# A change to a kernel

A Trainium2 kernel in raw Bass. Each change is traced through the code before it is run; then its result is given, and at the end why.

## The inputs

From the reference program:

~~~python
kernel_name = 'mk_conv_preact_d4_conv_nhwc128_r2_9071e2'
~~~

The reference program's inputs, by name, type and shape:

~~~text
x: float32 [16, 48, 48, 64]
L0_conv_Wf: float32 [64, 132]
L0_conv_bf: float32 [132]
L0_conv_k0: float32 [3, 3, 1, 64]
L0_conv_k1: float32 [5, 5, 1, 64]
L0_conv_k2: float32 [7, 7, 1, 64]
L0_conv_Wh: float32 [64, 64]
L0_conv_bh: float32 [64]
L0_conv_gamma: float32 [64]
L0_conv_beta: float32 [64]
L0_conv_Wp: float32 [64, 64]
L0_conv_bp: float32 [64]
L1_conv_ln_w: float32 [64]
L1_conv_ln_b: float32 [64]
L1_conv_w1: float32 [512, 64]
L1_conv_w2: float32 [64, 256]
L2_conv_A_kernel: float32 [64, 7, 7]
L2_conv_B_kernel: float32 [64, 7, 7]
L2_conv_gate_A_kernel: float32 [64, 7, 7]
L2_conv_gate_B_kernel: float32 [64, 7, 7]
L2_conv_W_out: float32 [64, 64]
L2_conv_b_out: float32 [64]
L3_conv_kernel: float32 [3, 3, 64, 64]
L3_conv_bias: float32 [64]
L3_conv_offset_w: float32 [3, 3, 64, 18]
L3_conv_offset_b: float32 [18]
~~~

## The kernel

This version passes the check below. Parts that the changes do not touch are left out, as marked.

~~~python
import concourse.bass as bass
from concourse import mybir
from collections import namedtuple
from contextlib import ExitStack
FP32 = mybir.dt.float32
BF16 = mybir.dt.bfloat16
I32 = mybir.dt.int32
U32 = mybir.dt.uint32
ALU = mybir.AluOpType
ACT = mybir.ActivationFunctionType
AX = mybir.AxisListType
B, H, W, C = 16, 48, 48, 64
HW = H * W
PITCH = W + 4
PP = PITCH + W
NR = H // 2
# ... lines 17 to 20 left out
ORG = 50
# ... lines 22 to 27 left out
PR, PC = 4, 6
BR, BC_ = H // PR, W // PC
NPAT = BR * BC_
NPOS = PR * PC
HR, HC = PR + 6, PC + 6
KP = HR * HC
WIN = (PR - 1) * HC + PC
ZL2 = 168
YD = BR + 2
NH = 2 * H
TAB = (H + 1) * (W + 1)
NI = 4
# ... lines 40 to 47 left out
class Link:
    def __init__(self, eng, sem):
        self.eng, self.sem, self.base, self.n = eng, sem, 0, 0
    def start(self, base):
        self.base, self.n = base, 0
    def __call__(self, ins):
        self.n += 1
        ins.then_inc(self.sem, 1)
        self.eng.wait_ge(self.sem, self.base + self.n)
def upto(eng, sem, value):
    if not isinstance(value, int) or value > 0:
        eng.wait_ge(sem, value)
# ... lines 60 to 63 left out
def sems(nc, ctx, names):
    handles = [nc.alloc_semaphore(name=n) for n in names.split()]
    def give_back():
        nc.clear_and_free_semaphores(handles)
        nc.all_engine_barrier()
    ctx.callback(give_back)
    return namedtuple("Semaphores", names)(*handles)
class Tensors:
    def __init__(self, nc, ctx, ins, out):
        def sb(name, shape, dt=FP32):
            return ctx.enter_context(nc.sbuf_tensor(name, shape, dt))
        self.ins, self.out = ins, out
        self.zl0 = nc.dram_tensor("zl0", (C, ZL0), FP32).ap()
        self.zl2 = nc.dram_tensor("zl2", (C, 3, ZL2), FP32).ap()
        self.xh = nc.dram_tensor("x_halo", (NI, 4 * HC * YD * BC_ * C), FP32).ap()
        self.q = nc.dram_tensor("q_all", (B, HW, C), FP32).ap()
        self.x1 = nc.dram_tensor("x1_all", (B, HW, C), FP32).ap()
        self.x2 = nc.dram_tensor("x2_all", (B, HW, C), FP32).ap()
# ... lines 82 to 110 left out
def apv(t, offset, dims):
    return bass.AP(t.tensor, t.offset + offset, dims)
def phase_prep(nc, T):
    I = T.ins
    with ExitStack() as ctx:
        def sb(name, shape, dt=FP32):
            return ctx.enter_context(nc.sbuf_tensor(name, shape, dt))
        S = sems(nc, ctx, "p_load p_taps p_const p_dve p_pe p_zero p_pad p_toep p_iota")
# ... lines 119 to 147 left out
        ps = ctx.enter_context(nc.psum_tensor("ps", [128, 512], FP32))
# ... lines 149 to 179 left out
        def _(sp):
            for dst, src in taps:
                with nc.allow_non_contiguous_dma(reason="few weights"):
                    sp.dma_start(dst, src).then_inc(S.p_taps, 16)
            sp.wait_ge(S.p_const, 1)
            for dst, src in loads:
                with nc.allow_non_contiguous_dma(reason="few weights"):
                    sp.dma_start(dst, src).then_inc(S.p_load, 16)
# ... lines 188 to 210 left out
            sp.dma_start(T.zl2, z2[:, :, :]).then_inc(S.p_pad, 16)
            sp.wait_ge(S.p_pad, 16 * (6 * NGRP + 5))
        @block.gpsimd
        def _(pool):
# ... lines 215 to 246 left out
        def _(dve):
# ... lines 248 to 325 left out
        def _(pe):
# ... lines 327 to 343 left out
class GroupNorm:
    USES = 4 * NI
    def __init__(self, nc, ctx, T):
        def sb(name, shape):
            return ctx.enter_context(nc.sbuf_tensor("gn_" + name, shape, FP32))
        self.nc, self.T = nc, T
# ... lines 350 to 356 left out
        self.S = sems(nc, ctx, "gn_squared gn_reduced gn_summed gn_var gn_std")
    def use(self, G, stage, m):
        return G * self.USES + stage * NI + m
    def act_square(self, act, xs, sq, i):
        upto(act, self.S.gn_reduced, i)
        self.nc.scalar.activation(sq, xs, ACT.Square).then_inc(self.S.gn_squared, 1)
    def act_std(self, act, np_, i):
        act.wait_ge(self.S.gn_var, i + 1)
        self.nc.scalar.activation(self.rs[0:np_, :], self.m2[0:np_, :], ACT.Sqrt).then_inc(self.S.gn_std, 1)
    def pe_sum(self, pe, ps, np_, i):
        pe.wait_ge(self.S.gn_reduced, i + 1)
        ones = self.T.onesp if np_ == PP else self.T.onesg
        return self.nc.tensor.matmul(ps[0:np_, :], ones[0:np_, 0:np_], self.red[0:np_, :], start=True, stop=True).then_inc(self.S.gn_summed, 1)
    def dve_sums(self, dve, np_, xs, sq, i):
        v = self.nc.vector
        v.tensor_reduce(self.red[0:np_, 0:C], xs.rearrange("p j c -> p c j"), AX.X, ALU.add)
        dve.wait_ge(self.S.gn_squared, i + 1)
        v.tensor_reduce(self.red[0:np_, C:2 * C], sq.rearrange("p j c -> p c j"), AX.X, ALU.add).then_inc(self.S.gn_reduced, 1)
    def dve_var(self, dve, link, ps, np_, i):
        v = self.nc.vector
        dve.wait_ge(self.S.gn_summed, i + 1)
        ms, m2 = self.ms[0:np_, :], self.m2[0:np_, :]
        link(v.tensor_reduce(ms, ps[0:np_, :].rearrange("p (g t) -> p g t", t=2), AX.X, ALU.add))
        mean, sqm = self.ms[0:np_, 0:NG], self.ms[0:np_, NG:C]
        link(v.tensor_tensor(m2, mean, mean, ALU.mult))
        link(v.scalar_tensor_tensor(m2, m2, -1.0, sqm, ALU.mult, ALU.add))
        v.tensor_scalar(m2, m2, 0.0, 1e-5, ALU.max, ALU.add).then_inc(self.S.gn_var, 1)
# ... lines 384 to 394 left out
def pair_dma(nc, eng, tile, dram, n, sem, load):
    for h, part in enumerate(halves(tile)):
        side = dram[bass.ds(n, 1), h, :, :, :].rearrange("a w r c -> (a w) r c")
        with nc.allow_non_contiguous_dma(reason="256-byte rows"):
            eng.dma_start(part, side).then_inc(sem, 16) if load else eng.dma_start(side, part).then_inc(sem, 16)
# ... lines 400 to 406 left out
def conv_mms(nc, ps, lhs_of, rhs_of, reach):
    for k, off in enumerate(range(-reach, reach + 1)):
        last = nc.tensor.matmul(ps, lhs_of(off), rhs_of(off), start=(k == 0), stop=(off == reach))
    return last
class Stages:
    COUNT = 6
    def __init__(self, nc, ctx):
        self.sem = sems(nc, ctx, "stage").stage
    def enter(self, eng, G, i):
        upto(eng, self.sem, 4 * (G * self.COUNT + i))
# ... lines 417 to 423 stand in the diff
        self.nc, self.T, self.st, self.gn = nc, T, st, gn
        self.S = sems(nc, ctx, "a_x_in0 a_x_in1 a_used a_xn a_xt_full a_xt_free a_q_full a_c_full a_q_free a_c_free a_q_out0 a_q_out1")
        self.xs = sb("xs", [PP, 2, NR, C])
        self.sq = sb("sq", [PP, NR, C])
# ... lines 428 to 431 left out
        self.pst = [bank(pb[k], C + 1, (4, PP)) for k in range(2)]
        self.psq = bank(pb[2], PP, (6, C + 4))
        self.psc = bank(pb[3], PP, (8, C))
        self.psn = pb[4][:, 0:2 * C]
        self.xd = T.ins["x"].rearrange("b (r h) w c -> b h w r c", h=2)
        self.qd = T.q.rearrange("b (r h w) c -> b h w r c", h=2, w=W)
    def sp(self, sp, G, k):
        nc, T, S = self.nc, self.T, self.S
        x_in, q_out = (S.a_x_in0, S.a_x_in1), (S.a_q_out0, S.a_q_out1)
        def load(m):
            pair_dma(nc, sp, self.xs[:, m % 2, :, :], self.xd, G * NI + m, x_in[m % 2], True)
# ... lines 443 to 445 left out
        if k == 0:
            self.st.enter(sp, G, 0)
            for u in range(2):
                sp.dma_start(self.xs[W:PITCH, u, :, :].rearrange("p r c -> p (r c)"), T.zgap[:, 0:NR * C]).then_inc(x_in[u], 16)
# ... lines 450 to 460 left out
    def act(self, act, G, k):
        nc, T, S, gn = self.nc, self.T, self.S, self.gn
        x_in, q_out = (S.a_x_in0, S.a_x_in1), (S.a_q_out0, S.a_q_out1)
        if k == 0:
            self.st.enter(act, G, 0)
        if k < NI:
            act.wait_ge(x_in[k % 2], 80 * G + 16 + 32 * (k // 2 + 1))
# ... lines 468 to 492 left out
        nc, T, S, gn = self.nc, self.T, self.S, self.gn
# ... lines 494 to 521 left out
    def dve(self, dve, link, G, k):
        nc, T, S, gn, v = self.nc, self.T, self.S, self.gn, self.nc.vector
        x_in = (S.a_x_in0, S.a_x_in1)
        if k == 0:
            self.st.enter(dve, G, 0)
# ... lines 527 to 530 left out
        if k < NI:
            i = gn.use(G, 0, k)
            dve.wait_ge(x_in[k % 2], 80 * G + 16 + 32 * (k // 2 + 1))
            gn.dve_sums(dve, PP, self.xs[:, k % 2, :, :], self.sq[:, :, :], i)
            gn.dve_var(dve, link, self.psn, PP, i)
# ... lines 536 to 543 left out
            xu = self.xn[:, k % 2, :, 0:C]
            v.tensor_tensor(xu, self.xs[:, k % 2, :, :], gn.rows(gn.a, PP, NR), ALU.mult).then_inc(S.a_used, 1)
            dve.wait_ge(S.a_used, NI * G + k + 1)
            v.tensor_tensor(xu, xu, gn.rows(gn.d, PP, NR), ALU.add).then_inc(S.a_xn, 1)
        if k == NI:
# ... lines 549 to 555 stand in the diff
        self.nc, self.T, self.st = nc, T, st
        self.S = sems(nc, ctx, "b_t00 b_t01 b_t10 b_t11 b_t20 b_t21 b_gap b_halo b_c0 b_c1 b_c2 b_g0 b_g1 b_g2 b_mir b_acc b_mean b_ctx b_gt")
        S = self.S
        self.t_in = ((S.b_t00, S.b_t01), (S.b_t10, S.b_t11), (S.b_t20, S.b_t21))
        self.full, self.done = (S.b_c0, S.b_c1, S.b_c2), (S.b_g0, S.b_g1, S.b_g2)
        self.tt = sb("tt", [PP, 2, OB[2] + 4 * LB[2]])
        self.b1 = sb("x1", [PP, 4, 16, NR + 4])
        self.b2 = sb("x2", [PP, 3, 16, NR + 4])
# ... lines 564 to 566 left out
        self.ps = [bank(pb[l], PP, (16, NR)) for l in range(3)]
        self.psm = [bank(pb[3 + k], PP, (16, NR)) for k in range(2)]
        self.psg = bank(pb[0], C, (NI,))
    def sp(self, sp, G, k):
        nc, T, S = self.nc, self.T, self.S
        def load(l, q):
            for hi in range(2):
                src = bass.AP(T.zl0.tensor, T.zl0.offset + ORG + PITCH * (1 - hi) - (W - 1) + BASE0[l] * PITCH + 4 * q * ZL0,
                              [[1, W], [ZL0, 4], [1, LB[l]]])
                dst = halves(self.tt[:, q % 2, OB[l]:OB[l] + 4 * LB[l]])[hi].rearrange("p (c t) -> p c t", c=4)
                sp.dma_start(dst, src).then_inc(self.t_in[l][q % 2], 16)
        if k == 0:
            self.st.enter(sp, G, 1)
# ... lines 580 to 591 left out
    def pe(self, pe, G, k):
        nc, T, S = self.nc, self.T, self.S
# ... lines 594 to 599 left out
        for l in range(3):
# ... lines 601 to 607 left out
            for c in range(4):
# ... lines 609 to 611 left out
                def rhs(off):
                    if l == 0:
                        return T.R[:, 4 * q + c, :, R0 + off:R0 + off + NR]
                    src = self.b1[:, q % 4, :, :] if l == 1 else self.b2[:, q % 3, :, :]
# ... lines 616 to 630 left out
        nc, T, S = self.nc, self.T, self.S
# ... lines 632 to 654 left out
    def dve(self, dve, link, G, k):
        nc, T, S, v = self.nc, self.T, self.S, self.nc.vector
        mid = slice(R0, R0 + NR)
        if k == 0:
            self.st.enter(dve, G, 1)
# ... lines 660 to 664 left out
        if 0 <= q < 16:
# ... lines 666 to 669 left out
            gate = [bc(T.R[:, C + 1 + l, :, mid], four, 1) for l in range(3)]
# ... lines 671 to 673 left out
            link(v.tensor_tensor(rc, x1, gate[0], ALU.mult))
            dve.wait_ge(S.b_mir, 16 * G + q + 1)
            link(v.tensor_tensor(self.tmp[:, :, :, :], pm, gate[1], ALU.mult))
            link(v.tensor_tensor(rc, rc, self.tmp[:, :, :, :], ALU.add))
            link(v.tensor_tensor(self.tmp[:, :, :, :], x3, gate[2], ALU.mult))
            v.tensor_tensor(rc, rc, self.tmp[:, :, :, :], ALU.add).then_inc(S.b_acc, 1)
            dve.wait_ge(S.b_acc, 16 * G + q + 1)
        if k == 18:
# ... lines 682 to 688 stand in the diff
        self.nc, self.T, self.st = nc, T, st
        self.S = sems(nc, ctx, "c_x_in0 c_x_in1 c_q_in0 c_q_in1 c_t_full c_t_free c_gw c_gwr c_m_full c_m_free c_xo c_sq c_var c_std c_aug c_x1 c_out0 c_out1")
        self.xs = sb("xs", [PP, 2, NR, C])
        self.qs = sb("qs", [PP, 2, NR, C])
        self.ct = sb("ct", [C + 2, NR, PP])
        self.xo = sb("xo", [PP, 2, NR, C + 1])
        self.xt = sb("xt", [C + 1, NR, PP])
        self.sq = sb("sq", [PP, NR, C])
# ... lines 697 to 700 left out
        self.pst = [bank(pb[k], C + 2, (4, PP)) for k in range(2)]
        self.psm = [bank(pb[2 + k], PP, (8, C)) for k in range(2)]
        self.psw = pb[4]
# ... lines 704 to 710 left out
    def sp(self, sp, G, k):
        nc, T, S = self.nc, self.T, self.S
        x_in, q_in, out = (S.c_x_in0, S.c_x_in1), (S.c_q_in0, S.c_q_in1), (S.c_out0, S.c_out1)
        def load_q(m):
            pair_dma(nc, sp, self.qs[:, m % 2, :, :], self.qd, G * NI + m, q_in[m % 2], True)
        def load_x(m):
            pair_dma(nc, sp, self.xs[:, m % 2, :, :], self.xd, G * NI + m, x_in[m % 2], True)
        if k == 0:
            self.st.enter(sp, G, 2)
            for u in range(2):
                for t, sem in ((self.qs, q_in), (self.xs, x_in)):
                    sp.dma_start(t[W:PITCH, u, :, :].rearrange("p r c -> p (r c)"), T.zgap[:, 0:NR * C]).then_inc(sem[u], 16)
# ... lines 723 to 740 left out
        nc, T, S = self.nc, self.T, self.S
# ... lines 742 to 779 left out
    def act(self, act, G, k):
        nc, T, S = self.nc, self.T, self.S
# ... lines 782 to 788 left out
        if k < NI:
# ... lines 790 to 796 left out
            nc.scalar.activation(self.sq[:, :, :], self.xo[:, u, :, 0:C], ACT.Square).then_inc(S.c_sq, 1)
# ... lines 798 to 802 left out
    def dve(self, dve, link, G, k):
        nc, T, S, v = self.nc, self.T, self.S, self.nc.vector
        x_in, q_in = (S.c_x_in0, S.c_x_in1), (S.c_q_in0, S.c_q_in1)
        if k == 0:
            self.st.enter(dve, G, 2)
        if 1 <= k <= NI:
            m, m2 = k - 1, self.turns(k, True, 3)
            u = m % 2
            dve.wait_ge(x_in[u], 80 * G + 16 + 32 * (m // 2 + 1))
            for g in range(3):
                dve.wait_ge(S.c_m_full, 24 * G + m2 + g + 1)
                v.tensor_tensor(self.sq[:, 8 * g:8 * g + 8, :], self.psm[(m2 + g) % 2],
                                bc(self.rs[:, u, 8 * g:8 * g + 8], [PP, 8, C], 2), ALU.mult).then_inc(S.c_m_free, 1)
            dve.wait_ge(S.c_m_free, 24 * G + m2 + 3)
            v.tensor_tensor(self.xs[:, u, :, :], self.xs[:, u, :, :], self.sq[:, :, :], ALU.add).then_inc(S.c_x1, 1)
            dve.wait_ge(S.c_x1, NI * G + m + 1)
        if k < NI:
# ... lines 820 to 822 left out
            for g in range(3):
                dve.wait_ge(S.c_m_full, 24 * G + m1 + g + 1)
                v.tensor_tensor(self.xo[:, u, 8 * g:8 * g + 8, 0:C], self.qs[:, u, 8 * g:8 * g + 8, :], self.psm[(m1 + g) % 2], ALU.mult)\
# ... lines 826 to 828 left out
            link(v.tensor_reduce(s1, self.xo[:, u, :, 0:C], AX.X, ALU.add))
# ... lines 830 to 832 left out
            link(v.tensor_reduce(s2, self.sq[:, :, :], AX.X, ALU.add))
# ... lines 834 to 836 left out
            polished(nc, link, self.rs[:, u, :], self.rt[:, :], s2)
            v.tensor_tensor(self.xo[:, u, :, C], s2, self.rs[:, u, :], ALU.mult).then_inc(S.c_aug, 1)
        if k == NI:
            self.st.leave(dve)
# ... lines 841 to 847 stand in the diff
            return tmp.enter_context(nc.sbuf_tensor("l_" + name, shape, dt))
        F = self.F
        self.nc, self.T, self.st, self.gn = nc, T, st, gn
        self.S = sems(nc, ctx, "l_in0 l_in1 l_xn l_sqh l_var l_std l_rstd l_ln l_hq l_tr_free l_tr_full l_ab_full l_relu l_fs l_gs l_g "
                               "l_gq l_o_full l_o_free l_x2 l_out0 l_out1")
        self.xs = sb("xs", [128, 2, J, C])
        self.sq = sb("sq", [128, J, C])
# ... lines 855 to 860 left out
        self.eg = sb("eg", [128, J // 2, F])
# ... lines 862 to 866 left out
        self.ptr = [pb[k][:, :].bitcast(BF16)[:, 0:768].rearrange("p (a b) -> p a b", a=6) for k in range(2)]
        self.pab = [bank(pb[k], 128, (2, F)) for k in (1, 2, 3)]
        self.pso = bank(pb[4], 128, (6, C))
        self.psn = pb[4][:, 6 * C:8 * C]
        self.sd, self.od = (t.rearrange("b (j p) c -> b p j c", p=128) for t in (T.x1, T.x2))
    def sp(self, sp, G, k):
        nc, T, S = self.nc, self.T, self.S
# ... lines 874 to 894 left out
    def pe(self, pe, G, k):
        nc, T, S, gn = self.nc, self.T, self.S, self.gn
        NT = J // 6 + J // 3
        def h_transposes(m):
            pe.wait_ge(S.l_hq, NI * G + m + 1)
            for q in range(J // 6):
                i = m * NT + q
                upto(pe, S.l_tr_free, NI * NT * G + i - 1)
                for t in range(6):
                    last = nc.tensor.transpose(self.ptr[i % 2][:, t, :], self.hq[:, 6 * q + t, :, :].rearrange("p a c -> p (a c)"), T.identb[:, :])
                last.then_inc(S.l_tr_full, 1)
# ... lines 906 to 919 left out
        if k == 0:
            self.st.enter(pe, G, 3)
            gn.pe_sum(pe, self.psn, 128, gn.use(G, 1, 0))
        if k == self.HEAD - 1:
            h_transposes(0)
        m, p = divmod(k - self.HEAD, self.PER)
        if k < self.HEAD or m == NI:
            return
        ahead = m < NI - 1
        if p == 0:
            pe.wait_ge(S.l_tr_free, NI * NT * G + m * NT + J // 6)
            for j in range(J):
                upto(pe, S.l_g, NI * J * G + J * m + max(j - 2, 0))
# ... lines 933 to 936 left out
        if p == 1 and ahead:
            gn.pe_sum(pe, self.psn, 128, gn.use(G, 1, m + 1))
        if p == 4:
            pe.wait_ge(S.l_gq, 2 * NI * G + 2 * m + 1)
            for q in range(3):
                g_transposes(m, q)
            products(m, 0)
        if p == 5:
            pe.wait_ge(S.l_gq, 2 * NI * G + 2 * m + 2)
            for q in range(3, 6):
                g_transposes(m, q)
            products(m, 1)
            products(m, 2)
        if p == 6 and ahead:
            h_transposes(m + 1)
        if p == 6 and not ahead:
            pe.wait_ge(S.l_o_full, 3 * NI * (G + 1))
            self.st.leave(pe)
    def act(self, act, G, k):
        nc, T, S, gn = self.nc, self.T, self.S, self.gn
        NT = J // 6 + J // 3
        lin = (S.l_in0, S.l_in1)
        def square(m):
            act.wait_ge(lin[m % 2], 32 * G + 16 * (m // 2 + 1))
            gn.act_square(act, self.xs[:, m % 2, :, :], self.sq[:, :, :], gn.use(G, 1, m))
# ... lines 962 to 1001 left out
        ahead = m < NI - 1
# ... lines 1003 to 1032 left out
    def dve(self, dve, link, G, k):
        nc, T, S, gn, v = self.nc, self.T, self.S, self.gn, self.nc.vector
# ... lines 1035 to 1043 left out
        def sums(m):
            dve.wait_ge(lin[m % 2], 32 * G + 16 * (m // 2 + 1))
            gn.dve_sums(dve, 128, self.xs[:, m % 2, :, :], self.sq[:, :, :], gn.use(G, 1, m))
        def variance(m):
            gn.dve_var(dve, link, self.psn, 128, gn.use(G, 1, m))
        def normalise(m):
            gn.dve_scale(dve, link, 128, gn.use(G, 1, m))
            link(v.tensor_tensor(xn, self.xs[:, m % 2, :, :], gn.rows(gn.a, 128, J), ALU.mult))
            v.tensor_tensor(xn, xn, gn.rows(gn.d, 128, J), ALU.add).then_inc(S.l_xn, 1)
            dve.wait_ge(S.l_xn, NI * G + m + 1)
            link(v.tensor_reduce(self.s1[:, :], xn, AX.X, ALU.add))
            link(v.tensor_scalar(self.s1[:, :], self.s1[:, :], -1.0 / C, None, ALU.mult))
            link(v.tensor_tensor(self.hm[:, :], self.s1[:, :], self.s1[:, :], ALU.mult))
            dve.wait_ge(S.l_sqh, NI * G + m + 1)
            link(v.tensor_reduce(self.s2[:, :], self.ex[:, :, :], AX.X, ALU.add))
            link(v.scalar_tensor_tensor(self.s2[:, :], self.s2[:, :], 1.0 / C, self.hm[:, :], ALU.mult, ALU.subtract))
            v.tensor_scalar(self.s2[:, :], self.s2[:, :], 0.0, 1e-5, ALU.max, ALU.add).then_inc(S.l_var, 1)
# ... lines 1061 to 1089 left out
        def g_quantised(m, half):
            part = slice(J // 2 * half, J // 2 * (half + 1))
# ... lines 1092 to 1112 left out
        m, p = divmod(k - self.HEAD, self.PER)
        if k < self.HEAD or m == NI:
            return
        ahead = m < NI - 1
        if p == 0:
            g_of(m)
        if p == 1:
            if ahead:
                sums(m + 1)
            g_scale(m)
            if ahead:
                variance(m + 1)
        if p == 2 and ahead:
            normalise(m + 1)
        if p == 3:
            g_quantised(m, 0)
            if ahead:
# ... lines 1130 to 1132 left out
        if p == 5 and ahead:
            h_scaled(m + 1)
        if p == 6:
            if ahead:
                h_quantised(m + 1)
            result(m)
# ... lines 1139 to 1145 stand in the diff
        self.nc, self.T, self.st, self.gn = nc, T, st, gn
# ... lines 1147 to 1168 stand in the diff
                sp.dma_start(dst, apv(d, x * C, [[W * C, H], [1, n * C]])).then_inc(sem, 16)
        def store(m):
            xo, d = self.xo[:, :, :, :], T.xh[m]
            row = list(xo.ap[0])[0]
            step = (YD * BC_ * C, HC * YD * BC_ * C)
            rows = [((ym - 3) % 4, 4, BR, ym, (ym + 1) // 4, 0) for ym in range(4)]
            rows += [(H - 3, 1, 3, 0, 0, 1), (0, 1, 1, 3, 12, 1), (1, 1, 2, 0, 13, 1)]
            for y, dy, n, ym, yd, across in rows:
                if not across:
                    yd = (y + 3) // 4
                for h in range(2):
                    src = apv(xo, (2 * y + h) * row, [[2 * dy * row, n], [4 * C, HC], [1, 4 * C]])
                    dst = apv(d, ym * step[1] + yd * BC_ * C + 4 * C * h, [[step[1] if across else BC_ * C, n], [step[0], HC], [1, 4 * C]])
                    sp.dma_start(dst, src).then_inc(S.n_out, 16)
        def patches(m):
            d = T.xh[m]
            step = YD * BC_ * C
            for r in (0, 4, 8):
                n = HC * min(4, HR - r)
# ... lines 1188 to 1201 stand in the diff
            patches(k)
            if k + 2 < NI:
                load_x(k + 2)
        if k == len(self.STEPS) - 1:
# ... lines 1206 to 1274 stand in the diff
            if m < NI:
                last = nc.scalar.activation(self.gas[:, :, :], self.pga, ACT.Copy)
            last.then_inc(S.d_gc, 1)
        if 0 <= m < NI:
            ab, i = self.ab, NI * G + m
            upto(act, S.d_h, i)
            if k < NI:
                act.wait_ge(gn.S.gn_reduced, gn.use(G, 2, k) + 1)
            act.wait_ge(S.d_bt, 8 * (i + 1))
            nc.scalar.activation(ab, T.H[:, m, :, :], ACT.Abs).then_inc(S.d_abs, 1)
            act.wait_ge(S.d_abs, i + 1)
            nc.scalar.activation(ab, ab, ACT.Exp, scale=-1.0).then_inc(S.d_exp, 1)
            act.wait_ge(S.d_exp, i + 1)
            nc.scalar.activation(ab, ab, ACT.Ln, bias=1.0).then_inc(S.d_sp, 1)
        if k == len(self.STEPS) - 1:
            act.wait_ge(S.d_at, G + 1)
            nc.scalar.activation(T.zz, T.zz, ACT.Sigmoid).then_inc(S.d_e2, 1)
            act.wait_ge(S.d_e2, G + 1)
# ... lines 1293 to 1308 stand in the diff
            src = apv(xs, 0, [list(xs.ap[0]), [C, HC], [PC * C, 4], [1, C]])
# ... lines 1310 to 1321 stand in the diff
            c1, zz = self.c1, T.zz
            z4 = zz.rearrange("c (m k) -> c m k", m=NI)
            v.tensor_tensor(z4, z4, ap, ALU.mult).then_inc(S.d_at, 1)
            dve.wait_ge(S.d_e2, G + 1)
            link(v.tensor_scalar(c1, zz, -1.0, 1.0, ALU.mult, ALU.add))
            link(v.scalar_tensor_tensor(zz, c1, 1.0, zz, ALU.add, ALU.mult))
            link(v.tensor_tensor(c1, c1, c1, ALU.mult))
            link(v.scalar_tensor_tensor(zz, c1, 1.0, zz, ALU.add, ALU.mult))
            link(v.tensor_tensor(c1, c1, c1, ALU.mult))
            link(v.scalar_tensor_tensor(zz, c1, 1.0, zz, ALU.add, ALU.mult))
            v.tensor_scalar(zz, zz, 256.0 / 255.0, None, ALU.mult).then_inc(S.d_zz, 1)
            dve.wait_ge(S.d_zz, G + 1)
            self.st.leave(dve)
    def final(self, dve, G, m):
        T, S, v = self.T, self.S, self.nc.vector
        i = NI * G + m
        dve.wait_ge(S.d_sp, i + 1)
        h = T.H[:, m, :, :]
# ... lines 1340 to 1346 stand in the diff
        self.nc, self.T, self.st, self.gn = nc, T, st, gn
        self.S = sems(nc, ctx, "f_in0 f_in1 f_pad f_one f_ta_full f_ta_free f_zz f_m_full f_m_free f_y_full f_y_free f_x3 f_xn f_dup f_off f_o_free "
                               "f_idx f_cw f_x3_out f_table f_i_out")
        S = self.S
        self.x_in = (S.f_in0, S.f_in1)
        self.xs = sb("xs", [NH, 2, NR, C])
        self.sq = sb("sq", [NH, NR, C])
        self.xn = sb("xn", [NH, NR, 2, C])
# ... lines 1355 to 1364 left out
        self.pth = [pb[k][0:C, 0:3 * NPAT].rearrange("p (i a b) -> p i a b", i=3, a=BR) for k in range(2)]
        self.pta = [bank(pb[k], 128, (4, NH)) for k in range(2)]
        self.pm = [bank(pb[2 + k], NH, (8, C)) for k in range(2)]
        self.py = [bank(pb[2 + k], 128, (J // 2, 54)) for k in range(2)]
        self.po = bank(pb[4], 128, (J, KK, 2))
        self.psn = pb[3][:, 0:2 * C]
# ... lines 1371 to 1377 left out
    def sp(self, sp, G, k):
        nc, T, S = self.nc, self.T, self.S
# ... lines 1380 to 1382 left out
        def load(m):
            sp.dma_start(self.xs[:, m % 2, :, :], side(T.x2, m)).then_inc(self.x_in[m % 2], 16)
# ... lines 1385 to 1389 left out
        if p == 0 and 1 <= j <= NI:
# ... lines 1391 to 1394 left out
            for dy in range(2):
                for dx in range(2):
                    for h in range(2):
                        dst = self.tab[G][m, 1 - dy:1 - dy + H, 1 - dx + NR * h:1 - dx + NR * h + NR, (2 * dy + dx) * C:(2 * dy + dx + 1) * C]
                        src = apv(xn, h * row[0], [[2 * row[0], H], [2 * C, NR], [1, C]])
                        with nc.allow_non_contiguous_dma(reason="256-byte rows"):
                            sp.dma_start(dst, src).then_inc(S.f_table, 16)
# ... lines 1402 to 1422 left out
        nc, T, S, gn = self.nc, self.T, self.S, self.gn
# ... lines 1424 to 1487 left out
        nc, T, S, gn = self.nc, self.T, self.S, self.gn
# ... lines 1489 to 1546 left out
    def dve(self, dve, link, G, k):
        nc, T, S, gn, v = self.nc, self.T, self.S, self.gn, self.nc.vector
# ... lines 1549 to 1552 left out
        if p == 0 and j < NI:
            xs = self.xs[:, j % 2, :, :]
            dve.wait_ge(S.f_ta_free, 56 * G + self.turn_h(j) + 8)
            hd, zz = self.ht[0:C, :], T.zz[:, 96 * j:96 * j + 96].rearrange("c (a r b w) -> c a r b w", a=2, r=PR, b=2)
            for a in range(2):
                at = apv(hd, a * (H - PR) * W, [list(hd.ap[0]), [W, PR], [W - PC, 2], [1, PC]])
                last = v.tensor_tensor(at, at, zz[:, a, :, :, :], ALU.mult)
            last.then_inc(S.f_zz, 1)
            dve.wait_ge(self.x_in[j % 2], 16 * (NI // 2 * G + j // 2 + 1))
# ... lines 1562 to 1568 left out
        if p == 1 and j < NI:
# ... lines 1570 to 1579 left out
            v.tensor_tensor(xn, xn, gn.rows(gn.d, NH, NR), ALU.add).then_inc(S.f_xn, 1)
# ... lines 1581 to 1584 left out
        nc, T, S, v = self.nc, self.T, self.S, self.nc.vector
# ... lines 1586 to 1606 left out
class Deform:
# ... lines 1608 to 1610 left out
    def __init__(self, nc, ctx, T, pv, pw, pc):
        def sb(name, shape, dt=FP32):
            return ctx.enter_context(nc.sbuf_tensor("e_" + name, shape, dt))
        self.nc, self.T = nc, T
        self.S = sems(nc, ctx, "e_i_in0 e_i_in1 e_xr_in0 e_xr_in1 e_cw e_g0a e_g0b e_g1a e_g1b e_vw e_v_full e_v_free e_o_full e_res e_out e_one")
        S = self.S
# ... lines 1617 to 1634 left out
        nc, T, S = self.nc, self.T, self.S
# ... lines 1636 to 1656 left out
        nc, S = self.nc, self.S
# ... lines 1658 to 1660 left out
    def pool(self, pool, G, t):
        nc, T, S = self.nc, self.T, self.S
# ... lines 1663 to 1666 left out
        for part, (q0, q1) in enumerate(self.PARTS):
            pool.wait_ge(S.e_vw, 2 * self.TILES * G + 2 * t + 1 + part)
            for q in range(q0, q1):
                off = bass.IndirectOffsetOnAxis(ap=self.idx[:, u, j * KK + q:j * KK + q + 1], axis=0)
                nc.gpsimd.indirect_dma_start(self.gb[k][:, 4 * q:4 * q + 4, :].rearrange("p a c -> p (a c)"), None, T.table[G], off)\
                    .then_inc(self.gin[k][part], 16)
# ... lines 1673 to 1676 left out
        nc, T, S = self.nc, self.T, self.S
# ... lines 1678 to 1703 left out
        nc, S = self.nc, self.S
# ... lines 1705 to 1711 left out
    def dve(self, dve, G, t):
        nc, S, v = self.nc, self.S, self.nc.vector
        m, j = divmod(t, J)
        if t < self.TILES:
            u, k = m % 2, t % self.NB
            half = j // (J // 2)
            if j % (J // 2) == 0:
# ... lines 1719 to 1721 left out
                src = self.cws[:, u, J // 2 * half:J // 2 * (half + 1), :]
                v.tensor_copy(self.cwp.rearrange("p j k c -> p j (k c)"), src).then_inc(S.e_cw, 1)
                dve.wait_ge(S.e_cw, 8 * G + 2 * m + half + 1)
            dve.wait_ge(S.e_v_full, self.TILES * G + t)
            for part, (k0, k1) in enumerate(self.PARTS):
                dve.wait_ge(self.gin[k][part], (self.TILES // self.NB * G + t // self.NB + 1) * (k1 - k0) * 16)
# ... lines 1728 to 1733 left out
    def result(self, dve, G, r):
        S, v = self.S, self.nc.vector
        m, q = divmod(r, 3)
        u = m % 2
        if q == 0:
            dve.wait_ge(self.xr_in[u], 32 * G + 16 * (m // 2 + 1))
# ... lines 1740 to 1747 stand in the diff
        order += [(None, t) for t in range(tiles, upto_now)] + [(s, k)]
        tiles, done = max(tiles, upto_now), done + w
    return order + [(None, t) for t in range(tiles, Deform.TILES + 1)]
def body(nc, T):
    with ExitStack() as ctx:
        pb = [ctx.enter_context(nc.psum_tensor(f"e_p{n}", [128, 512], FP32)) for n in ("v", "w", "c")]
        E = Deform(nc, ctx, T, *pb)
        gn = GroupNorm(nc, ctx, T)
        st = Stages(nc, ctx)
        T.R = ctx.enter_context(nc.sbuf_tensor("region", [PP, C + 4, NI, RW], FP32))
        flat = T.R[:, :, :, :].rearrange("p c b r -> p (c b r)")
        T.H = flat[0:NPAT, 0:NI * C * NPOS].rearrange("p (m c k) -> p m c k", m=NI, c=C)
        T.spare = flat[0:NH, NI * C * NPOS:NI * C * NPOS + NR * C].rearrange("p (j c) -> p j c", j=NR)
        T.gate = flat[0:NPAT, NI * C * NPOS + NR * C:NI * C * NPOS + NR * C + 16 * NPOS].rearrange("p (u c k) -> p u c k", u=2, c=8)
        T.zz = ctx.enter_context(nc.sbuf_tensor("d_zz", [C, NI * 96], FP32))[:, :]
        stages = []
        for name in "abcldf":
            with ExitStack() as tmp:
                p = [tmp.enter_context(nc.psum_tensor(f"{name}_p{k}", [128, 512], FP32)) for k in range(5)]
                args = {"a": (gn, p), "b": (p,), "c": (p,), "l": (gn, p), "d": (gn, p), "f": (gn, p)}[name]
# ... lines 1768 to 1774 stand in the diff
        def _(sp):
            E.sp_begin(sp)
            for s, k in steps:
                stages[s].sp(sp, 0, k)
            for i in range(NGRP - 1):
                for s, k in order:
                    E.sp(sp, i, k) if s is None else stages[s].sp(sp, i + 1, k)
# ... lines 1782 to 1784 left out
        def _(pool):
# ... lines 1786 to 1789 left out
        def _(pe):
            E.pe_begin(pe)
            for s, k in steps:
                stages[s].pe(pe, 0, k)
            for i in range(NGRP - 1):
                for s, k in order:
                    E.pe(pe, i, k) if s is None else stages[s].pe(pe, i + 1, k)
# ... lines 1797 to 1799 left out
        def _(act):
# ... lines 1801 to 1808 left out
        def _(dve):
# ... lines 1810 to 1822 left out
        T = Tensors(nc, ctx, ins, out)
# ... lines 1824 to 1844 left out
~~~

## The check

Each version is built for the chip and then run in the instruction-level simulator with its race detector on. The run must end, and the outputs must be finite and agree with the reference within bounds. A version can fail by a data race, a semaphore race, a deadlock, NaN or inf, wrong values, a read of memory that it has not written, or a refusal by the build. The simulator fills memory that was never written with NaN and refuses most reads of bytes that still belong to an earlier tile.

## Change 1, to the kernel above

~~~diff
--- before.py
+++ after.py
@@ -417,7 +417,7 @@
     def leave(self, eng):
         eng.sem_inc(self.sem, 1)
 class StageA:
-    STEPS = [1.2, 1.6, 1.6, 1.6, 1.2, 0.2]
+    STEPS = [20, 27, 27, 27, 20, 3]
     def __init__(self, nc, ctx, tmp, T, st, gn, pb):
         def sb(name, shape, dt=FP32):
             return tmp.enter_context(nc.sbuf_tensor("a_" + name, shape, dt))
@@ -549,7 +549,7 @@
             dve.wait_ge(S.a_c_free, 12 * (G + 1))
             self.st.leave(dve)
 class StageB:
-    STEPS = [1.0] * 19
+    STEPS = [8] * 19
     def __init__(self, nc, ctx, tmp, T, st, pb):
         def sb(name, shape, dt=FP32):
             return tmp.enter_context(nc.sbuf_tensor("b_" + name, shape, dt))
@@ -682,7 +682,7 @@
             link(v.memset(T.R[:, C + 1, :, mid], 1.0))
             self.st.leave(dve)
 class StageC:
-    STEPS = [0.9, 1.5, 1.5, 1.5, 1.0, 0.2]
+    STEPS = [22, 34, 34, 34, 16, 4]
     def __init__(self, nc, ctx, tmp, T, st, pb):
         def sb(name, shape, dt=FP32):
             return tmp.enter_context(nc.sbuf_tensor("c_" + name, shape, dt))
@@ -841,7 +841,7 @@
 class StageL:
     HEAD = 3
     PER = 7
-    STEPS = [0.9, 0.9, 1.0] + [1.0, 0.9, 0.9, 1.0, 1.0, 0.8, 1.0] * (NI - 1) + [1.0, 0.6, 0.4, 1.0, 1.0, 0.4, 0.6] + [0.1]
+    STEPS = [17, 10, 14] + [14, 10, 10, 10, 10, 8, 12] * (NI - 1) + [14, 8, 6, 10, 10, 6, 8] + [1]
     F = 4 * C
     def __init__(self, nc, ctx, tmp, T, st, gn, pb):
         def sb(name, shape, dt=FP32):
@@ -1139,7 +1139,7 @@
         if p == 6 and not ahead:
             self.st.leave(dve)
 class StageD:
-    STEPS = [0.7, 1.2, 1.2, 1.2, 1.0, 0.4]
+    STEPS = [14, 38, 36, 36, 34, 34, 12]
     def __init__(self, nc, ctx, tmp, T, st, gn, pb):
         def sb(name, shape, dt=FP32):
             return tmp.enter_context(nc.sbuf_tensor("d_" + name, shape, dt))
@@ -1147,22 +1147,24 @@
         self.S = sems(nc, ctx, "n_in0 n_in1 n_done n_out d_wd d_x0 d_x1 d_conv d_c d_e d_bt d_ga d_gc d_abs d_exp d_sp d_h d_at d_e2 d_zz")
         S = self.S
         self.x_in, self.p_in = (S.n_in0, S.n_in1), (S.d_x0, S.d_x1)
-        self.xs = sb("xs", [NH, 2, NR + 6, C])
-        self.xo = sb("xo", [NH, HC, 4, C])
         self.px = sb("px", [KP, 2, BR, BC_, C])
         self.wd = sb("wd", [KP, C, 3, WIN])
         self.gas = sb("gas", [WIN, C, 4])
+        xs1 = sb("xs1", [NH, NR + 6, C])
+        xs0 = sb("xs0", [NH, NR + 6, C])
+        self.xs = [t[:, :, :] for t in (xs0, xs1)]
+        self.xo = sb("xo", [NH, HC, 4, C])
         self.c1 = self.px[0:C, 0, 0, 0:6, :].rearrange("p b c -> p (b c)")
         self.sq, self.eg = T.spare, T.gate
         self.ab = T.spare.rearrange("p j c -> p (j c)").rearrange("p (c k) -> p c k", c=C)
         self.psx = [t.rearrange("p (c k) -> p c k", k=64) for t in (pb[0][0:NPAT, :], pb[1][0:NPAT, :])]
         self.pga = pb[2][0:WIN, 0:256].rearrange("p (c k) -> p c k", k=4)
         self.pgt = pb[2][0:C, 256:256 + 4 * WIN].rearrange("p (a b k) -> p a b k", a=2, b=2)
-        self.psn = pb[3][:, 0:2 * C]
+        self.psn = pb[4][:, 6 * C:8 * C]
     def sp(self, sp, G, k):
         nc, T, S = self.nc, self.T, self.S
         def load_x(m):
-            xs, d, sem = self.xs[:, m % 2, :, :], T.x2[G * NI + m], self.x_in[m % 2]
+            xs, d, sem = self.xs[m % 2], T.x2[G * NI + m], self.x_in[m % 2]
             row = list(xs.ap[0])[0]
             for h, w0, n, x in ((0, 3, NR + 3, 0), (0, 0, 3, W - 3), (1, 0, NR + 3, NR - 3), (1, NR + 3, 3, 0)):
                 dst = apv(xs, h * row + w0 * C, [[2 * row, H], [1, n * C]])
@@ -1188,14 +1190,22 @@
                 src = apv(d, r // 4 * BC_ * C, [[step, n], [1, NPAT * C]])
                 sp.dma_start(self.px[HC * r:HC * r + n, m % 2, :, :, :].rearrange("p a b c -> p (a b c)"), src).then_inc(self.p_in[m % 2], 16)
         if k == 0:
+            load_x(0)
+        if k == 1:
             self.st.enter(sp, G, 4)
-            load_x(0)
             load_x(1)
-            src = apv(T.zl2, 0, [[1, KP], [ZL2, 3 * C], [1, WIN]])
-            sp.dma_start(self.wd[:, :, :, :].rearrange("p c s w -> p (c s) w"), src).then_inc(S.d_wd, 16)
+            for part in range(2):
+                src = apv(T.zl2, part * (C // 2) * 3 * ZL2, [[1, KP], [ZL2, 3 * C // 2], [1, WIN]])
+                dst = self.wd[:, C // 2 * part:C // 2 * (part + 1), :, :]
+                if part == 1:
+                    sp.wait_ge(S.n_out, 224 * (NI * G + 1))
+                    patches(0)
+                sp.dma_start(dst.rearrange("p c s w -> p (c s) w"), src).then_inc(S.d_wd, 16)
+            load_x(2)
         if k < NI:
             sp.wait_ge(S.n_done, NI * G + k + 1)
             store(k)
+        if 1 <= k < NI:
             sp.wait_ge(S.n_out, 224 * (NI * G + k + 1))
             if k >= 2:
                 sp.wait_ge(S.d_conv, NI * G + k - 1)
@@ -1206,69 +1216,80 @@
             self.st.leave(sp)
     def pe(self, pe, G, k):
         nc, T, S, gn = self.nc, self.T, self.S, self.gn
-        m = k - 1
-        if k == 0:
+        m, n = k - 2, k - 1
+        px = self.px[:, m % 2, :, :, :].rearrange("p a b c -> p (a b) c")
+        def conv(c):
+            if m == 0 and c % 4 == 0:
+                pe.wait_ge(S.d_wd, 32 * G + 16 * (c // 4 + 1))
+            upto(pe, S.d_bt, 8 * (NI * G + m) + c - 1)
+            for i in range(8):
+                ch = 8 * c + i
+                rhs = apv(self.wd[:, ch, 0:2, :], 0, [list(self.wd[:, :, :, :].ap[0]), [WIN, 2], [HC, PR], [1, PC]])
+                out = self.psx[c % 2][:, i, 0:2 * NPOS].rearrange("p (s a b) -> p s a b", s=2, a=PR)
+                last = nc.tensor.matmul(out, px[:, :, ch], rhs, start=True, stop=True)
+            last.then_inc(S.d_c, 1)
+        if k == 1:
             self.st.enter(pe, G, 4)
-        if k < NI:
-            if k >= 2:
-                pe.wait_ge(S.d_gc, (NI + 1) * G + k - 1)
+        if k < 2:
             gn.pe_sum(pe, self.psn, NH, gn.use(G, 2, k))
         if 0 <= m < NI:
-            px = self.px[:, m % 2, :, :, :].rearrange("p a b c -> p (a b) c")
-            if m == 0:
-                pe.wait_ge(S.d_wd, 16 * (G + 1))
             pe.wait_ge(self.p_in[m % 2], 48 * (NI // 2 * G + m // 2 + 1))
-            for c in range(8):
-                turn = 8 * (NI * G + m) + c
-                upto(pe, S.d_bt, turn - 1)
-                for i in range(8):
-                    ch = 8 * c + i
-                    rhs = apv(self.wd[:, ch, 0:2, :], 0, [list(self.wd[:, :, :, :].ap[0]), [WIN, 2], [HC, PR], [1, PC]])
-                    out = self.psx[c % 2][:, i, 0:2 * NPOS].rearrange("p (s a b) -> p s a b", s=2, a=PR)
-                    last = nc.tensor.matmul(out, px[:, :, ch], rhs, start=True, stop=True)
-                last.then_inc(S.d_c, 1)
-        if k >= 1:
-            if k >= 2:
-                pe.wait_ge(S.d_gc, (NI + 1) * G + k - 1)
-        if 0 <= m < NI:
+            for c in range(6):
+                conv(c)
+            if k < NI:
+                gn.pe_sum(pe, self.psn, NH, gn.use(G, 2, k))
+            conv(6)
+            conv(7)
+            if n >= 2:
+                pe.wait_ge(S.d_gc, (NI + 1) * G + n - 1)
             for ch in range(C):
                 rhs = self.px[:, m % 2, 0:BR:BR - 1, 0:BC_:BC_ - 1, ch]
                 last = nc.tensor.matmul(self.pga[:, ch, :].rearrange("p (a b) -> p a b", a=2), self.wd[:, ch, 2, :], rhs, start=True, stop=True)
-            if k == 1:
+            if n == 1:
                 last.then_inc(S.d_ga, 1)
                 pe.wait_ge(S.d_ga, (NI + 1) * G + 1)
                 pe.sem_inc(S.d_conv, 1)
-        if k >= 2:
+        if n >= 2:
+            if m == NI:
+                pe.wait_ge(S.d_gc, (NI + 1) * G + n - 1)
             for s in range(4):
                 last = nc.tensor.transpose(self.pgt[:, s // 2, s % 2, :], self.gas[:, :, s], T.ident[0:WIN, 0:WIN])
             last.then_inc(S.d_ga, 1)
-            pe.wait_ge(S.d_ga, (NI + 1) * G + k)
+            pe.wait_ge(S.d_ga, (NI + 1) * G + n)
             if m < NI:
                 pe.sem_inc(S.d_conv, 1)
         if k == len(self.STEPS) - 1:
             self.st.leave(pe)
     def act(self, act, G, k):
         nc, T, S, gn = self.nc, self.T, self.S, self.gn
-        m = k - 1
-        if k == 0:
+        m, n = k - 2, k - 1
+        def square():
+            act.wait_ge(self.x_in[k % 2], 64 * (NI // 2 * G + k // 2 + 1))
+            if m >= 1:
+                act.wait_ge(S.d_h, NI * G + m)
+            gn.act_square(act, self.xs[k % 2][:, 3:NR + 3, :], self.sq, gn.use(G, 2, k))
+        def gate(c):
+            turn = 8 * (NI * G + m) + c
+            act.wait_ge(S.d_c, turn + 1)
+            upto(act, S.d_bt, turn - 1)
+            nc.scalar.activation(self.eg[:, c % 2, :, :], self.psx[c % 2][:, :, 0:NPOS], ACT.Sigmoid).then_inc(S.d_e, 1)
+        if k == 1:
             self.st.enter(act, G, 4)
-        if k < NI:
-            act.wait_ge(self.x_in[k % 2], 64 * (NI // 2 * G + k // 2 + 1))
-            if k >= 2:
-                act.wait_ge(S.d_h, NI * G + k - 1)
-            gn.act_square(act, self.xs[:, k % 2, 3:NR + 3, :], self.sq, gn.use(G, 2, k))
+        if k < 2:
+            square()
             gn.act_std(act, NH, gn.use(G, 2, k))
         if 0 <= m < NI:
             for c in range(8):
-                turn = 8 * (NI * G + m) + c
-                act.wait_ge(S.d_c, turn + 1)
-                upto(act, S.d_bt, turn - 1)
-                nc.scalar.activation(self.eg[:, c % 2, :, :], self.psx[c % 2][:, :, 0:NPOS], ACT.Sigmoid).then_inc(S.d_e, 1)
-        if k >= 1:
-            act.wait_ge(S.d_ga, (NI + 1) * G + k)
-            if k >= 2:
+                gate(c)
+                if c == 1 and k < NI:
+                    square()
+                if c == 5 and k < NI:
+                    gn.act_std(act, NH, gn.use(G, 2, k))
+        if n >= 1:
+            act.wait_ge(S.d_ga, (NI + 1) * G + n)
+            if n >= 2:
                 for pr in range(2):
-                    dst = apv(T.zz, (k - 2) * 96 + pr * 48 + 41, [list(T.zz.ap[0]), [PC, 2], [-2 * PC, PR], [-1, PC]])
+                    dst = apv(T.zz, (n - 2) * 96 + pr * 48 + 41, [list(T.zz.ap[0]), [PC, 2], [-2 * PC, PR], [-1, PC]])
                     got = self.pgt[:, pr, :, :]
                     src = apv(got, 0, [list(got.ap[0]), [WIN, 2], [HC, PR], [1, PC]])
                     last = nc.scalar.activation(dst, src, ACT.Sigmoid)
@@ -1293,16 +1314,13 @@
             self.st.leave(act)
     def dve(self, dve, link, G, k):
         nc, T, S, gn, v = self.nc, self.T, self.S, self.gn, self.nc.vector
-        m = k - 1
-        if k == 0:
-            self.st.enter(dve, G, 4)
-        if 0 <= k - 2 < NI:
-            self.final(dve, G, k - 2)
-        if k < NI:
-            i, xs = gn.use(G, 2, k), self.xs[:, k % 2, :, :]
+        m = k - 2
+        xs = self.xs[k % 2]
+        def sums():
             dve.wait_ge(self.x_in[k % 2], 64 * (NI // 2 * G + k // 2 + 1))
-            gn.dve_sums(dve, NH, xs[:, 3:NR + 3, :], self.sq, i)
-            gn.dve_var(dve, link, self.psn, NH, i)
+            gn.dve_sums(dve, NH, xs[:, 3:NR + 3, :], self.sq, gn.use(G, 2, k))
+        def normalise():
+            i = gn.use(G, 2, k)
             gn.dve_scale(dve, link, NH, i)
             link(v.tensor_tensor(xs, xs, gn.rows(gn.a, NH, NR + 6), ALU.mult))
             upto(dve, S.n_out, 224 * (NI * G + k))
@@ -1310,12 +1328,28 @@
             gd = gn.d[0:NH, :]
             v.tensor_tensor(self.xo[:, :, :, :], src, apv(gd, 0, [list(gd.ap[0]), [0, HC], [0, 4], [1, C]]), ALU.add).then_inc(S.n_done, 1)
             dve.wait_ge(S.n_done, NI * G + k + 1)
+        if k == 1:
+            self.st.enter(dve, G, 4)
+        if k < 2:
+            sums()
+            gn.dve_var(dve, link, self.psn, NH, gn.use(G, 2, k))
+            normalise()
         if 0 <= m < NI:
             for c in range(8):
                 turn = 8 * (NI * G + m) + c
                 dve.wait_ge(S.d_e, turn + 1)
                 v.tensor_tensor(T.H[:, m, 8 * c:8 * c + 8, :], self.psx[c % 2][:, :, NPOS:2 * NPOS], self.eg[:, c % 2, :, :], ALU.mult)\
                     .then_inc(S.d_bt, 1)
+                if c == 0 and m >= 1:
+                    self.final(dve, G, m - 1)
+                if c == 3 and k < NI:
+                    sums()
+                if c == 5 and k < NI:
+                    gn.dve_var(dve, link, self.psn, NH, gn.use(G, 2, k))
+            if k < NI:
+                normalise()
+        if m == NI:
+            self.final(dve, G, NI - 1)
         if k == len(self.STEPS) - 1:
             dve.wait_ge(S.d_gc, (NI + 1) * (G + 1))
             ap = bc(T.apatch[:, :, :, :, :].rearrange("c a r b w -> c (a r b w)"), [C, NI, 96], 1)
@@ -1340,7 +1374,7 @@
         v.scalar_tensor_tensor(h, h, 0.0, self.ab, ALU.max, ALU.add).then_inc(S.d_h, 1)
         dve.wait_ge(S.d_h, i + 1)
 class StageF:
-    STEPS = [0.8, 0.6, 0.4] + [1.0, 0.8, 0.7] * (NI - 1) + [0.7, 0.5, 0.5, 0.4, 0.1]
+    STEPS = [20, 14, 12] + [25, 20, 16] * (NI - 1) + [18, 12, 14, 6, 1]
     def __init__(self, nc, ctx, tmp, T, st, gn, pb):
         def sb(name, shape, dt=FP32):
             return tmp.enter_context(nc.sbuf_tensor("f_" + name, shape, dt))
@@ -1740,8 +1774,13 @@
         dve.wait_ge(S.e_o_full, 12 * G + r + 1)
         xr = self.xr[:, u, 6 * q:6 * q + 6, :]
         v.tensor_tensor(xr, xr, self.pso, ALU.add).then_inc(S.e_res, 1)
+def sequence(stages):
+    order = [(s, k, w) for s, stage in enumerate(stages) for k, w in enumerate(stage.STEPS)]
+    early = next(i for i, (s, k, _) in enumerate(order) if isinstance(stages[s], StageD) and k == 0)
+    at = next(i for i, (s, k, _) in enumerate(order) if isinstance(stages[s], StageL) and k == StageL.HEAD + 2 * StageL.PER + 1)
+    return order[:at + 1] + [order[early]] + order[at + 1:early] + order[early + 1:]
 def plan(stages):
-    steps = [(s, k, w) for s, stage in enumerate(stages) for k, w in enumerate(stage.STEPS)]
+    steps = sequence(stages)
     total, done, tiles, order = sum(w for _, _, w in steps), 0.0, 0, []
     for s, k, w in steps:
         upto_now = min(Deform.TILES, int(done / total * Deform.TILES) + 1)
@@ -1768,7 +1807,7 @@
                 kind = {"a": StageA, "b": StageB, "c": StageC, "l": StageL, "d": StageD, "f": StageF}[name]
                 stages.append(kind(nc, ctx, tmp, T, st, *args))
         order = plan(stages)
-        steps = [(s, k) for s, stage in enumerate(stages) for k in range(len(stage.STEPS))]
+        steps = [(s, k) for s, k, _ in sequence(stages)]
         dve_links = nc.alloc_semaphore(name="links")
         block = ctx.enter_context(nc.Block())
         @block.sync
~~~

### Trace

1. Hunks in order.
- StageA, B, C, L and F `STEPS`: weights only, same list lengths. StageD `STEPS`: 6 entries become 7.
- StageD `__init__`: `xs` split into `xs0` and `xs1`, allocation order changed, `psn` moves from `pb[3]` to `pb[4][:, 6*C:8*C]`.
- D.sp: `load_x(0)` at k=0 before `st.enter`; `wd` loaded by two DMAs on `d_wd`, with a `n_out` wait and `patches(0)` between them; `load_x(2)` at k=1.
- D.pe: m becomes k-2, n = k-1; `conv(c)` with a split `d_wd` wait; `pe_sum` placed between conv 5 and 6.
- D.act and D.dve: the same shift, with norm work interleaved; `final` comes after c=0.
- `sequence`: D step 0 is moved into stage L; `steps` and `order` both use it.

2. Weights. `plan` uses them only as `done / total`, so the changed ratios between them alter the interleave with Deform tiles, the same way on every engine that follows `order`. Length 3+7*3+7+1 = 32 for L is unchanged. Nothing follows from these hunks alone.

3. Space. Old xs: 2*30*64*4 = 15360 bytes; new: 2*7680 = 15360. The total is unchanged. With BR=12, BC_=8, WIN=42, the offsets in D's block are: px 49152, wd 32256, gas 1024, xs1 7680, so xs0 starts at 90112 and xo at 97792. Whether L's tensors end below 90112 depends on lines left out; no finding is taken from that.

4. Position of the early step. `at` is L step HEAD + 2*PER + 1 = 18; divmod(15, 7) gives m=2, p=1. Engines therefore run L(2,1), D0, L(2,2). GroupNorm indices in group 0: L image 3 is use 1*4+3 = 7, and D image 0 is 8. On DVE, L(2,1) runs `sums(3)` and `variance(3)`, so counts run 7 then 8 in increasing order.

5. Does D0 disturb the state of use 7? L(2,2) runs `normalise(3)`, which begins `gn.dve_scale(dve, link, 128, gn.use(G, 1, m))`. Between them D0 runs `dve_var(..., NH, 8)`, writing `self.ms[0:96]` and `self.m2[0:96]`, and `act_std` writing `self.rs[0:96]`. These buffers carry no index. The body of `dve_scale` is left out, but the statistics it scales with have no other printed home. So image 3 of L would be normalised on partitions 0..95 with what D's image 0 left in these buffers, and on 96..127 with its own statistics. That leads to finite but shifted values. How far they move past the check is left open, since a layer norm follows.

6. Can D0 hang? SP's `store(0)` waits `n_done` 1, from DVE in D0. DVE needs `x_in[0]` at 64: four DMAs of `load_x(0)`, issued before that wait. PE needs `gn_reduced` 9, from `sums`; `sums` needs `gn_squared` 9 from ACT, which needs `gn_reduced` 8, done in L(2,1). No cycle is printed. L's `act_std` call is left out.

7. Does `load_x(0)` read x2 of image 0 after its store? The SP lines of L are left out. The input buffer of image 2 was loaded before step 18, so an earlier output wait is plausible, but it is not shown.

8. PSUM `psn`. In D, `psx` uses pb[0], pb[1], `pga` and `pgt` use pb[2], `psn` pb[4]. PE writes `psn` for k=2 between conv 5 and conv 6, after `gn_reduced`; DVE reads it in `dve_var` after `gn_summed`. No other D tensor shares pb[4]. At D0 the bank is L's: `pso` columns 0..383 and `psn` 384..511. L's products for m=2 start at p=4, after D0 in PE order; whether DVE or ACT could still be reading `pso` of m=1 is governed by `result(1)` at L(1,6), before L(2,1) on DVE, and the sum waits on DVE's `gn_reduced`. Closed.

9. The `wd` load. SP at k=1 issues part 0 with `.then_inc(S.d_wd, 16)`, then waits `n_out` 224, issues `patches(0)`, then part 1 with `.then_inc(S.d_wd, 16)`. SP never waits on `d_wd` between them, and the `n_out` wait covers only store(0). Can both be in flight? Store(0) was issued at step D0, long before, so the wait may already hold; part 0 may still be moving when part 1 starts.

10. PE: `if m == 0 and c % 4 == 0: pe.wait_ge(S.d_wd, 32 * G + 16 * (c // 4 + 1))`. At G=0, c=0 waits for 16, c=4 for 32. The total 32 is sound. The 16 is meant as "part 0 landed". The Trainium skill (DMA: Bandwidth & Descriptors) states that a DMA's 16 increments come from engines finishing independently, and that with two DMAs in flight on one semaphore an intermediate 16 may be reached with the later one's increments. One engine done with both parts and another done with neither gives 16 with part 0 incomplete.

11. Does another wait close it? Before conv(0) PE waits `p_in[0]` at 48, the three DMAs of `patches(0)`, issued between the parts. The same page says completion is not FIFO per issuing engine, so the landing of patches proves part 0 complete only if it used the same engines and each engine's ordering carried over. Patches rows are 48, 48 and 48 partitions (HC*4), part 0 has KP=144 as its outer count, above the 128 partition limit were it so; checking KP: HR = 10, HC = 12, KP = 120.

12. Corrected: HR=10, so patches rows are 48, 48, 24 and part 0 spans 120 partitions. By the k rule 120 gives 15 engines on both sides, with the sixteenth increment written by the sequencer at once for each DMA. That makes mixing easier: two early increments stand at issue. The 48-row patches can use 16 engines, so per-engine ordering might cover the data, but no wait on `d_wd` itself separates the parts. The wait for 16 can be met by either DMA's increments.

13. Other counts. `x_in[0]`: load 0 then load 2 (at k=1, after `n_out` of image 0, hence after `n_done`): 64, 128, with waits 64*(k//2+1). Load 2 is issued after DVE's normalise read xs0. `d_conv`, `d_ga`: n runs 1..5, incrementing to 5 per group, NI+1 = 5. `d_gc` is waited before `pga` reuse at n-1. `final(m-1)` precedes the next square through `d_h` ≥ m. These hold.

14. Weighing. Two faults remain. The `d_wd` wait at 16 with both parts in flight is met in D step 2 of the first group and concerns the semaphore itself, which the race detector examines. The shared statistics in step 5 would only show when outputs are compared, and its size is less sure. The forecast is a semaphore race on `d_wd`, with wrong values as second choice.

Verdict before the run: it fails with a semaphore race (chance of passing: 22 in 100).

### Result

The version failed with a semaphore race.

~~~text
SemaphoreRace: PE (I-13214) waits for semaphore $197 d_wd >= 16, which can be met by SP (I-622) (incremented it to 16) and also by SP (I-627) (incremented it to 32): on hardware the wait may pass after either.
~~~

## Trying a fix

Steps 9, 10 and 12 found it: I-13214 is PE's wait for 16, I-622 the first `wd` part and I-627 the second, both on `d_wd`. SP must see part 0 complete before issuing part 1; waiting after `patches(0)` lets those loads overlap it.

~~~diff
--- before.py
+++ after.py
@@ -1201,4 +1201,5 @@
                     sp.wait_ge(S.n_out, 224 * (NI * G + 1))
                     patches(0)
+                    sp.wait_ge(S.d_wd, 32 * G + 16)
                 sp.dma_start(dst.rearrange("p c s w -> p (c s) w"), src).then_inc(S.d_wd, 16)
             load_x(2)
~~~

The second part's increments now follow the full 16 of the first, so PE's wait at 16 means part 0 alone. The new wait depends only on a DMA already issued, so it adds no cycle, and no count or space changes. The risk is what the race hid: D step 0 still runs between `variance(3)` and `normalise(3)` of stage L and may replace their statistics, which could bring wrong values. A pass is somewhat likelier than not. Chance of passing: 62 in 100.

The patched version gave wrong values.

~~~text
output 0 (16, 48, 48, 64): relative error 8.996e-01 (under 2e-2 is asked for); farthest at (3, 35, 28, 36): 37.89986801147461 for -69.03338623046875
~~~

### A second try, on top of the first

The first try's race is gone, and another fault that it hid now shows. The bound is 2e-2 and the relative error is 8.996e-01, with the farthest element in batch 3, image 3 of the first group. Step 5 of the trace fits it. `sequence` puts D step 0 behind L step 3 + 14 + 1 = 18, that is m=2, p=1. There DVE runs `variance(3)`, use 7; D step 0 then runs `dve_var` and `act_std` for use 8 over the same `gn.ms`, `gn.m2` and `gn.rs`, and only L step 19 runs `normalise(3)`, likely with those values. The farthest position, 35 * 48 + 28 = 1708, lies on partition 1708 mod 128 = 44, among the 96 overwritten. D step 0 must come after `normalise(3)`, the last norm use of L, so it moves one step later and stays early.

~~~diff
--- before.py
+++ after.py
@@ -1779,5 +1779,5 @@
     order = [(s, k, w) for s, stage in enumerate(stages) for k, w in enumerate(stage.STEPS)]
     early = next(i for i, (s, k, _) in enumerate(order) if isinstance(stages[s], StageD) and k == 0)
-    at = next(i for i, (s, k, _) in enumerate(order) if isinstance(stages[s], StageL) and k == StageL.HEAD + 2 * StageL.PER + 1)
+    at = next(i for i, (s, k, _) in enumerate(order) if isinstance(stages[s], StageL) and k == StageL.HEAD + 2 * StageL.PER + 2)
     return order[:at + 1] + [order[early]] + order[at + 1:early] + order[early + 1:]
 def plan(stages):
~~~

L step 19 now finishes use 7 before D step 0 begins use 8, on every engine, and no norm use of L remains after it. PE prints nothing at p=2 or p=3, so bank 4 is used in the same order. Counts and space stay as they were. The risk is in left-out ACT lines: if the square behind `l_sqh` sits later than p=2, DVE and ACT would deadlock. A second source of wrong values is also possible, but a pass is likelier. Chance of passing: 77 in 100.

The patched version passed the check.

The pass confirms the wait on `d_wd` and the place of D step 0 together, and the l_sqh deadlock, a guess at left-out ACT lines, did not come. The patched version was not run on a chip. It cures both faults and gives up the overlap of the two `wd` loads. "SP must see part 0 complete before issuing part 1" is too strong: a semaphore for each part would also do. "D step 0 must come after `normalise(3)`" is too strong: separate statistics buffers for stage D would also do.

## Why change 1 failed

The rule for the first fault is in the Trainium skill's DMA page: each engine adds its own increment when its share lands, so with two DMAs on one semaphore the later one's early engines can fill the count. The earlier kernel was protected by one DMA and one wait, `16 * (G + 1)`. An increment that a wait did not count is safe once it is ordered after those counted, and SP's wait supplies that. By that page the wait for 16 does not itself show that part 0 has landed. Whether `conv(0)` could read `wd` channels that have not landed is left open: PE also waits for `p_in[0]`, and the increments of the later `patches(0)` may cover part 0 engine by engine, as step 12 notes.

The second fault is one of order without a race. `GroupNorm` has one set of statistics, and its index `i` counts semaphores but selects no buffer. A use must therefore run through its scaling before the next one writes, even where every wait is in order. The earlier kernel ran all of stage L before D step 0.

The trace in hindsight. The forecast was right. Steps 9 and 10 decided it: no wait on `d_wd` between the parts, and a wait for 16 that both can meet.

Step 5 found the second fault, and step 14 kept wrong values as second choice. The first try's run ended in wrong values, farthest in batch 3, and moving D step 0 one step later was the only edit between that run and the pass. The body of `dve_scale` stays unseen, but the runs bear out that it uses the shared statistics. Step 5 left the size open; the run put it far past the bound.

Step 11 is false in "Patches rows are 48, 48 and 48 partitions (HC*4)" and in "KP=144". The code has `HR, HC = PR + 6, PC + 6` with 4 and 6, so HR is 10, HC 12, KP 120, and the rows are 48, 48 and 24. Step 12 corrects it. Step 13 is false in that `d_conv` increments to 5 per group: PE raises it at n=1 and, under `if m < NI`, at n=2, 3 and 4, so to 4, which fits SP's wait for `NI * G + k - 1`; only `d_ga` reaches 5.

Steps 3, 6 and 7 rest partly on left-out lines. The patched version passed with that allocation unchanged and with that early load one step of stage L later.

To carry over. When one load is split into two DMAs on one semaphore and a consumer waits for the first part's count, check that something makes the issuer wait for the first DMA's full count before it issues the second, that the second is issued only after the consumer's wait has passed, or that each part has its own semaphore. When a step is moved ahead of others, check also that no buffer it overwrites still holds a value that a later step reads.
